# A change to a kernel

A Trainium2 kernel in Tile. Each change is traced through the code before it is run; then its result is given, and at the end why.

## The kernel

This version passes the check below. Parts that the changes do not touch are left out, as marked.

~~~python
import math
from contextlib import ExitStack
from types import SimpleNamespace
import numpy as np
import concourse.bass as bass
import concourse.tile as tile
from concourse import bass_isa, mybir
from concourse._compat import with_exitstack
from concourse.masks import make_identity
F32 = mybir.dt.float32
BF16 = mybir.dt.bfloat16
F32R = mybir.dt.float32r
I32 = mybir.dt.int32
U8 = mybir.dt.uint8
AF = mybir.ActivationFunctionType
ALU = mybir.AluOpType
AX = mybir.AxisListType
PSUM = bass.MemoryType.PSUM
P = 128
B, S, SK, D = 8, 256, 512, 128
H, DH = 16, 8
NT = B * S // P
NEG = -1.0e30
VW = DH + 1
# ... lines 25 to 41 left out
def _rope_tables():
    ar = np.arange(0, DH, 2, dtype=np.float32)
    theta = (np.float32(1.0) / (np.power(np.float32(10000.0), ar) / np.float32(DH))).astype(np.float32)
    at = (np.arange(B, dtype=np.float32)[:, None] * theta[None, :]).astype(np.float32)
    cos, sin = np.cos(at), np.sin(at)
    one = np.concatenate([cos, cos, -sin, sin], -1).astype(np.float32)
# ... lines 48 to 53 left out
def _weights(a):
# ... lines 55 to 101 left out
    fill = lambda m: np.concatenate([m.reshape(32, -1), np.zeros((96, m.size // 32), np.float32)], 0)
# ... lines 103 to 122 left out
def _pack(inputs):
    w = _weights(inputs)
    arrays, at = {}, {}
    for layer, mats in w.items():
# ... lines 127 to 139 left out
def _norm(E, b, engine=None):
    nc = E.nc
    st = E.ln.tile([P, 2, 6], F32, name="ln_st")
    mv = E.ln.tile([P, 2, 2], F32, name="ln_mv")
    for q in range(2):
        nc.vector.bn_stats(st[:, q, :], E.x[:, 2 * b + q, :])
        nc.vector.bn_aggr(mv[:, q, :], st[:, q, :])
    rstd = E.ln.tile([P, 2], F32, name="ln_rstd")
    nc.gpsimd.tensor_scalar(rstd, mv[:, :, 1], EPS, None, ALU.add)
    nc.gpsimd.tensor_tensor(rstd, rstd, E.neg_half[:, :2], ALU.pow)
    z = E.ln.tile([P, 2, D], F32, name="ln_z")
    for q in range(2):
        (engine or nc.vector).tensor_scalar(
            z[:, q, :], E.x[:, 2 * b + q, :], mv[:, q, 0:1], rstd[:, q : q + 1], ALU.subtract, ALU.mult
        )
    return z
def _normed(E, b, z, psum, turn_over=None):
    ps = psum.tile([P, 2, D], F32, tag="g", name="ln_ps")
    for q in range(2):
        if turn_over:
            turn_over(ps[:, q, :], z[:, q, :])
        else:
            E.nc.tensor.transpose(ps[:, q, :], z[:, q, :], E.ident)
    E.nc.scalar.copy(E.xt(b), ps.rearrange("p q t -> p (q t)"))
def _layer_norm(E, b, psum):
    _normed(E, b, _norm(E, b), psum)
def _pipeline(n, first, second, lag=1):
    for i in range(n + lag):
        if i < n:
            first(i)
        if i >= lag:
# ... lines 171 to 270 stand in the diff
            self.v.append(one.tile([P, SK // P, H * VW + 32 - VW], F32, name=f"mh_v{i}"))
            self.k.append(one.tile([P, H // 2, SK], F32R, name=f"mh_k{i}"))
            self.q.append(one.tile([P, H, S], F32R, name=f"mh_q{i}"))
        self.made = 0
    def fills(self):
        fill = self.E.nc.gpsimd.memset
        for q, k, v in zip(self.q, self.k, self.v):
            yield lambda k=k: fill(k[64:, :, :].bitcast(F32), 0.0)
# ... lines 279 to 285 stand in the diff
    def begin(self, layer, keys, bias=True):
        E, nc, W = self.E, self.E.nc, self.E.w(layer)
        self.layer, self.keys, self.bias = layer, keys, bias
        self.n = keys(0).shape[1]
        self.ready = {}
        if bias:
            ps = self.g.tile([P, D], F32, tag="g", name="mh_bps")
            bvt = self.one.tile([P, D], F32, tag="bvt", name="mh_bvt")
            nc.gpsimd.tensor_copy(bvt, W("bv").to_broadcast([P, D]))
            nc.tensor.matmul(ps, bvt, W("wo"), start=True, stop=True)
            self.row = self.one.tile([P, D], F32, tag="row", name="mh_row")
            nc.vector.tensor_tensor(self.row, ps, W("bo"), ALU.add)
    def steps(self, b):
        E, nc, W, n = self.E, self.E.nc, self.E.w(self.layer), self.n
        i, at = self.made % 2, n * (self.made // 2 % (SK // n))
        q, k = self.q.pop(0), self.k[i][:, :, at : at + n]
        self.q.append(q)
        v = self.v[i][:, at // P : (at + n) // P, :]
        self.made += 1
        got = {}
        def project(what, src, m):
            ps = self.g.tile([P, m], F32, tag="g", name=f"mh_{what}ps")
            self.mm(ps, W("w" + what), src, start=True, stop=True)
            full = self.one.tile([P, m], F32, tag=f"{what}f", name=f"mh_{what}f")
            nc.scalar.activation(full, ps, AF.Identity, bias=W("b" + what))
            parts = self.one.tile([P, 2, m], F32R, tag=f"{what}p", name=f"mh_{what}p")
            nc.gpsimd.tensor_copy(parts[:, 0, :], full)
            nc.gpsimd.tensor_tensor(parts[:, 1, :], full, parts[:, 0, :], ALU.subtract)
            got[what] = parts.bitcast(F32)
        def spread_k(j):
            to = k[:64, :, :].bitcast(F32).rearrange("(a j) s n -> j a s n", j=4)
            nc.sync.dma_start(to[j], got["k"][:, (0, 1, 0, 1)[j], :])
        def spread_q(r, j):
            to = q[32 * r : 32 * r + 32, r::2, :].bitcast(F32).rearrange("(d j) s n -> j d s n", j=4)
            nc.sync.dma_start(to[j], got["q"][64 * r : 64 * r + 64, (0, 0, 1, 1)[j], :])
        def values():
            ps = self.g.tile([P, n // P, D], F32, tag="g", name="mh_vps")
            for c in range(n // P):
                self.mm(ps[:, c, :], self.keys(b)[:, c * P : c * P + P], W("wv"), start=True, stop=True)
            to = v[:, :, : H * VW].rearrange("p k (h d) -> p k h d", d=VW)
            nc.scalar.copy(to[:, :, :, :DH], ps.rearrange("p k (h d) -> p k h d", d=DH))
        def rest():
            if self.bias:
                E.pre_add(b, self.row)
            self.ready[b] = SimpleNamespace(q=q, k=k, v=v)
        two = lambda f, g: lambda: (f(), g())
        spread = [lambda j=j: spread_k(j) for j in range(4)]
        spread += [lambda r=r, j=j: spread_q(r, j) for j in range(4) for r in range(2)]
        early = [lambda: project("k", self.keys(b), n), lambda: project("q", E.xt(b), S), rest]
        return early, [two(*spread[i : i + 2]) for i in range(0, 12, 2)], values
    def mm(self, *a, **kw):
        return self.E.tc.keep_in_program_order(self.E.nc.tensor.matmul(*a, **kw))
    def turn_over(self, out, in_):
        return self.E.tc.keep_in_program_order(self.E.nc.tensor.transpose(out, in_, self.E.ident))
    def first(self):
# ... lines 341 to 359 stand in the diff
    now = [0]
    def later(steps, f):
        todo.setdefault(now[0] + steps, []).append(f)
    units, extras = {}, {}
    def maxima(t):
        b, h = divmod(t, H)
        if h == 0 and key_bias:
            extras[b] = key_bias(b)
        if h % 4 == 0:
            u = units[t // 4] = SimpleNamespace(r=ready[b], es={}, extra=extras.get(b))
            u.nm = sm.tile([P, 2, 4], F32, name="mh_nm")
        u = units[t // 4]
        q, k = u.r.q[:TOP, h, :], u.r.k[:TOP, h // 2, :]
        def lowest(at, scores, lowered):
            rest = wk.tile([P, S if causal else n], BF16, name="mh_rest")
            nc.vector.tensor_tensor_reduce(
                rest[:, : scores.shape[1]], scores, lowered, -1.0, -FLOOR, ALU.add, ALU.min, accum_out=at
            )
        col = slice(h % 4, h % 4 + 1)
        if causal:
            ps = ps_a.tile([P, 3 * P], F32, tag="a", name="mh_sps")
            mm(ps[:, :P], q[:, :P], k[:, :P], start=True, stop=True, skip_group_check=True)
            mm(ps[:, P:], q[:, P:], k, start=True, stop=True, skip_group_check=True)
            by = (u.extra or E.causal)[0].rearrange("p i k -> p (i k)")
# ... lines 384 to 386 left out
        for c in range(2):
            ps = ps_a.tile([P, n], F32, tag="a", name="mh_sps")
            mm(ps, q[:, c * P : c * P + P], k, start=True, stop=True, skip_group_check=True)
            if mask is not None:
                lowest(u.nm[:, c, col], ps, mask[0][:, c, :])
            else:
                nc.vector.tensor_reduce(u.nm[:, c, col], ps, AX.X, ALU.max, negate=True)
    def turn(i):
        u = units[i]
        nm = u.nm
        hi = sm.tile([P, 2, 4], F32R, name="mh_hi")
        nc.gpsimd.tensor_copy(hi, nm)
        u.nx = sm.tile([P, 2, 2, 4], F32, name="mh_nx")
        nc.gpsimd.tensor_copy(u.nx[:, :, 0, :], hi)
        nc.gpsimd.tensor_tensor(u.nx[:, :, 1, :], nm, hi, ALU.subtract)
    def turned(i):
        u = units[i]
# ... lines 404 to 458 stand in the diff
            mm(ps[:, c, :], E.xt(b)[:, c * P : c * P + P], W("wg"), start=True, stop=True)
        gates[b] = gp.tile([P, 2, D], F32, name="mh_gates")
        nc.vector.tensor_tensor(gates[b], ps, W("bg").unsqueeze(1).to_broadcast([P, 2, D]), ALU.add)
        nc.scalar.activation(gates[b], gates[b], AF.Sigmoid)
    def combine(i):
        u = units.pop(i)
        b, u4 = divmod(i, 4)
        ops = ps_a.tile([P, S], F32, tag="a", name="mh_ops")
        for kt in range(nk):
            for r in range(4):
                moving = u.es[r, kt]
                at = (4 * u4 + r) * VW
                mm(
                    ops[32 * r : 32 * r + 32, S - moving.shape[1] :], u.r.v[:, kt, at : at + 32], moving,
                    start=kt == 0, stop=kt == nk - 1,
                )
        if u4 % 2 == 0:
            osbs[b] = wk.tile([P, 2, S], F32, name="mh_osb")
        nc.scalar.copy(osbs[b][:, u4 % 2, :], ops)
        if u4 % 2:
            later(slow, lambda: divide(b, u4 // 2))
    def divide(b, s2):
        if s2 == 0:
            outs[b] = wk.tile([P, 2, 4, 4, DH], F32, name="mh_o")
        osb = osbs.pop(b)
        ps = pg.tile([P, 2, 2, 4, 32], F32, tag="g", name="mh_otps")
# ... lines 485 to 493 left out
        for q in range(2):
            nc.vector.tensor_tensor(
                outs[b][:, q, 2 * s2 : 2 * s2 + 2, :, :], ps[:, q, :, :, :DH],
                rs[:, q, :, :].unsqueeze(3).to_broadcast([P, 2, 4, DH]), ALU.mult,
            )
        if s2:
            if gate:
                o = outs[b].rearrange("p q s r d -> p q (s r d)")
                nc.gpsimd.tensor_tensor(o, o, gates.pop(b), ALU.mult)
            later(2 * slow, lambda: finish(b))
    def finish(b):
        o = outs.pop(b).rearrange("p q s r d -> p q (s r d)")
        ps = pg.tile([P, 2, P], F32, tag="g", name="mh_ctps")
        for q in range(2):
            turn_over(ps[:, q, :], o[:, q, :])
        ot = wk.tile([P, 2, P], F32, name="mh_ot")
        nc.scalar.copy(ot, ps)
        later(slow, lambda: project_out(b, ot))
    def project_out(b, ot):
        ps = pg.tile([P, 2, D], F32, tag="g", name="mh_yps")
        for q in range(2):
            mm(ps[:, q, :], ot[:, q, :], W("wo"), start=True, stop=True)
        E.add(b, ps)
        z = _norm(E, b, nc.gpsimd)
# ... lines 518 to 523 stand in the diff
        now[0] = t
        b, h = divmod(t, H)
# ... lines 526 to 543 stand in the diff
            exps(t - lag)
        c = t - lag - 4
        if c % 4 == 0 and 0 <= c < H * B:
            combine(c // 4)
        for f in todo.pop(t, ()):
            f()
# ... lines 550 to 583 stand in the diff
        rt = rp.tile([P, B * 2], I32, name="km_rt")
        nc.sync.dma_start(rt, E.ins["key_mask_t"])
        nc.gpsimd.tensor_scalar(kt.rearrange("p b i -> p (b i)"), rt, 0.0, NEG, ALU.is_equal, ALU.mult)
    cq = pool.tile([P, 3, P], F32, name="km_cq")
    ck = pool.tile([P, 3, P], F32, name="km_ck")
    for c, pattern, cm in ((cq, -1, 1), (ck, 1, -1)):
        nc.gpsimd.memset(c, 0.0)
        for i in (0, 2):
            nc.gpsimd.affine_select(
                out=c[:, i, :], in_=c[:, i, :], compare_op=ALU.is_ge, fill=NEG, base=0,
                pattern=[[pattern, P]], channel_multiplier=cm,
            )
    def key_bias(b):
        mq = mk.tile([P, 3, P], BF16, name="km_q")
        nc.gpsimd.tensor_tensor(mq[:, 0:2, :], cq[:, 0:2, :], kb[:, b, 0:1, :].to_broadcast([P, 2, P]), ALU.add)
        nc.gpsimd.tensor_tensor(mq[:, 2, :], cq[:, 2, :], kb[:, b, 1, :], ALU.add)
        mt = mk.tile([P, 3, P], BF16, name="km_k")
        nc.gpsimd.tensor_scalar(mt[:, 0:2, :], ck[:, 0:2, :], kt[:, b, 0:1], None, ALU.add)
        nc.gpsimd.tensor_scalar(mt[:, 2, :], ck[:, 2, :], kt[:, b, 1:2], None, ALU.add)
        return mq, mt
    return key_bias
def _l3_xattn(E, ctx):
    _heads_attention(E, ctx, causal=True, key_bias=E.key_bias, gate=True)
def _top2(E, pool, v, n, before):
    nc = E.nc
    shape = [P, NT, n, n]
# ... lines 610 to 612 left out
    flat = eq.rearrange("p t a b -> p t (a b)")
# ... lines 614 to 621 left out
def _l0_ffn(E, ctx, pg):
    nc, W = E.nc, E.w("L0_ffn")
    wk = ctx.enter_context(E.tc.tile_pool(name="moe", bufs=2, side="right"))
# ... lines 625 to 627 left out
    with E.tc.tile_pool(name="moe1", bufs=1, side="right") as one:
        ps = pg.tile([P, NT, NE], F32, tag="g", name="moe_rps")
# ... lines 630 to 651 left out
    def up(g, e):
        xt = E.xt2(g)
# ... lines 654 to 665 left out
        ps = pg.tile([P, 4, D], F32, tag="g", name="moe_dps")
# ... lines 667 to 680 left out
    def unit(g):
        acts = {}
        def first(e):
# ... lines 684 to 686 left out
def _l1_attn(E, ctx, pg):
    nc, W = E.nc, E.w("L1_attn")
    one = ctx.enter_context(E.tc.tile_pool(name="ra1", bufs=1, side="right"))
    wk = ctx.enter_context(E.tc.tile_pool(name="ra", bufs=2, side="right"))
    pp = ctx.enter_context(E.tc.tile_pool(name="rap", bufs=3, side="right"))
    scale = DH ** -0.5
# ... lines 693 to 695 left out
    def row(i):
# ... lines 697 to 703 left out
        raw = qk[:, :, i, :].rearrange("p q (h d) -> p q h d", d=DH)
# ... lines 705 to 724 left out
        nc.scalar.activation(sc, sc, AF.Exp, scale=scale)
# ... lines 726 to 745 left out
def _l1_xattn(E, ctx, pg):
    nc, W = E.nc, E.w("L1_xattn")
    wk = ctx.enter_context(E.tc.tile_pool(name="xa", bufs=2, side="right"))
    pe = ctx.enter_context(E.tc.tile_pool(name="xae", bufs=4, side="right"))
    scale = D ** -0.5
    st = {}
    def weigh(b):
        ps = pg.tile([P, S], F32, tag="g", name="xa_qps")
        nc.tensor.matmul(ps, W("wq"), E.xt(b), start=True, stop=True)
        qt = wk.tile([P, S], F32, name="xa_q")
        nc.scalar.activation(qt, ps, AF.Identity, bias=W("bq"))
        ps = pg.tile([P, SK], F32, tag="g", name="xa_kps")
        nc.tensor.matmul(ps, W("wk"), E.keys(b), start=True, stop=True)
        kt = wk.tile([P, SK], F32, name="xa_k")
        nc.scalar.activation(kt, ps, AF.Identity, bias=W("bk"))
        es = []
        for q in range(2):
# ... lines 763 to 768 left out
            sm = pe.tile([P, 1], F32, name="xa_sm")
# ... lines 770 to 772 left out
        ps = pg.tile([P, 4, D], F32, tag="g", name="xa_vps")
# ... lines 774 to 777 left out
        st[b] = es, v
    def apply(b):
        es, v = st.pop(b)
        for q, (e, sm) in enumerate(es):
# ... lines 782 to 793 left out
def _l1_ffn(E, ctx, pg):
    nc, W = E.nc, E.w("L1_ffn")
    one = ctx.enter_context(E.tc.tile_pool(name="rk1", bufs=1, side="right"))
    wk = ctx.enter_context(E.tc.tile_pool(name="rk", bufs=2, side="right"))
# ... lines 798 to 808 left out
    def channels(g):
        mr, mk = mixed.pop((g, 0)), mixed.pop((g, 1))
        ps = pg.tile([P, 512], F32, tag="g", name="rk_kps")
        nc.tensor.matmul(ps, W("wk"), mk, start=True, stop=True)
# ... lines 813 to 815 left out
        ps = pg.tile([P, 4, D], F32, tag="g", name="rk_rps")
# ... lines 817 to 820 left out
        ps = pg.tile([P, 4, D], F32, tag="g", name="rk_ops")
# ... lines 822 to 831 left out
def _l2_attn(E, ctx, pg):
    nc, W = E.nc, E.w("L2_attn")
    wk = ctx.enter_context(E.tc.tile_pool(name="fa", bufs=2))
    scale = DH ** -0.5
    NO = len(OFFS)
    heads = lambda a: a.rearrange("p (h d) -> p h d", d=DH)
    st = {}
    def weigh(t):
        b, half = divmod(t, 2)
        at = slice(half * P, half * P + P)
# ... lines 842 to 845 left out
        ps = pg.tile([P, D], F32, tag="g", name="fa_qps")
# ... lines 847 to 874 left out
        nc.scalar.activation(a, a, AF.Exp, scale=scale)
# ... lines 876 to 880 left out
        st[t] = v[:, :no, :]
# ... lines 882 to 885 left out
        ps = pg.tile([P, P], F32, tag="g", name="fa_tps")
# ... lines 887 to 889 left out
        ps = pg.tile([P, D], F32, tag="g", name="fa_yps")
        nc.tensor.matmul(ps, ot, W("wo"), start=True, stop=True)
# ... lines 892 to 894 left out
    return lambda g: _pipeline(4, lambda i: weigh(4 * g + i), lambda i: apply(4 * g + i))
def _middle(E, names):
    with ExitStack() as last, ExitStack() as scope, ExitStack() as early:
        banks = lambda to, name, bufs, side="left": to.enter_context(
            E.tc.tile_pool(name=name, bufs=bufs, space=PSUM, side=side)
        )
        E.mid_ln = banks(last, "mid_ln", 1)
        mid = banks(scope, "mid_pg", 4, "right")
        moe = banks(early, "moe_pg", 3) if "L0_ffn" in names else None
        units = {}
        for n in names:
            if n != "L2_attn":
                units[n] = MIDDLE[n](E, scope, moe if n == "L0_ffn" else mid)
        for s in range(len(names) + 3):
            for k in reversed(range(len(names))):
                if not 0 <= s - k < 4:
                    continue
                if names[k] == "L2_attn":
                    if s == k:
                        early.close()
                        units["L2_attn"] = _l2_attn(E, last, banks(last, "fa_pg", 3))
                    if s == k + 3:
                        scope.close()
                        E.draining()
                units[names[k]](s - k)
def _l2_ffn(E, ctx):
# ... lines 921 to 927 stand in the diff
        n, w = to.shape[0], to.shape[1]
        u = t[:n, :w]
        engine.tensor_scalar(u, of, inv, 127.0, ALU.mult, ALU.min)
        engine.tensor_scalar(u, u, -128.0, ROUND, ALU.max, ALU.add)
        engine.tensor_scalar(to, u, -ROUND, None, ALU.add)
    def inverse(name, s, n=P):
        inv = one.tile([P, s.shape[1]], F32, name=name)
        nc.vector.reciprocal(inv[:n, :], s[:n, :])
        return inv
    def transposed(to, of):
        n, w = of.shape
        ps = pg.tile([P, P], F32, tag="g", name="qf_tps")
        nc.tensor.transpose(ps[:w, :n], of, E.ident[:n, :n])
        nc.vector.tensor_copy(to, ps[:w, :n])
    wq, ws = {}, {}
    for name in ("gate", "up"):
        s = one.tile([P, 3], F32, name=f"qf_s_{name}")
        wt = one.tile([P, 3, P], BF16, name=f"qf_w_{name}")
        for c, n in IC:
            src = W(name)[:n, c * P : c * P + P]
            nc.vector.tensor_reduce(s[:n, c : c + 1], src, AX.X, ALU.max, apply_absolute_value=True)
# ... lines 949 to 965 left out
    ps = pg.tile([P, P], F32, tag="g", name="qf_srow")
    nc.tensor.matmul(ps, E.ones, diag, start=True, stop=True)
# ... lines 968 to 987 left out
        for to, s in ((sg, ws["gate"]), (su, ws["up"])):
# ... lines 989 to 992 left out
    for g in range(4):
# ... lines 994 to 996 left out
        for c, n in IC:
            pgate = pg.tile([P, 512], F32, tag="g", name="qf_gps")
            nc.tensor.matmul(pgate[:n, :], wq["gate"][:, c, :n], xq, start=True, stop=True)
# ... lines 1000 to 1002 left out
            nc.scalar.activation(si[:n, :], pgate[:n, :], AF.Silu, scale=sg[:n, c : c + 1])
            o = h[:n, c, g, :]
            nc.vector.scalar_tensor_tensor(o, pup[:n, :], su[:n, c : c + 1], si[:n, :], ALU.mult, ALU.mult)
            nc.vector.tensor_reduce(hm[:n, 3 * g + c : 3 * g + c + 1], o, AX.X, ALU.max, apply_absolute_value=True)
# ... lines 1007 to 1009 left out
    for g in range(4):
# ... lines 1011 to 1013 left out
        ps = pg.tile([P, 4, D], F32, tag="g", name="qf_dps")
# ... lines 1015 to 1020 left out
        nc.vector.tensor_tensor(y, ps, srow.unsqueeze(1).to_broadcast([P, 4, D]), ALU.mult)
        for b in range(2):
            E.add(2 * g + b, y[:, 2 * b : 2 * b + 2, :])
            _layer_norm(E, 2 * g + b, pg)
        if g == 0:
            E.draining()
def _l3_ffn(E, ctx):
    nc, W = E.nc, E.w("L3_ffn")
# ... lines 1029 to 1035 stand in the diff
        nc.vector.tensor_scalar(w, W("qw")[:, i * D : i * D + D].bitcast(I32), 1.0 / 7.5, -1.0, ALU.mult, ALU.add)
        w3 = w.rearrange("p (g e) -> p g e", e=16)
        sc = W("scales")[:, i * 8 : i * 8 + 8].unsqueeze(2).to_broadcast([P, 8, 16])
        nc.vector.tensor_tensor(w3, w3, sc, ALU.mult)
        ps = pg.tile([P, D], F32, tag="g", name="lf_wps")
        nc.tensor.matmul(ps, w, E.ident, start=True, stop=False)
        nc.tensor.matmul(
            ps, W("la")[:32, i * D : i * D + D], W("lb")[:32, i * D : i * D + D], start=False, stop=True
        )
        nc.scalar.copy(weff[:, i, :], ps)
    flat = lambda v: v.rearrange("p b t -> p (b t)")
    two = lambda v: v.rearrange("p (b t) -> p b t", b=2)
    h = [E.xt2(g) for g in range(4)]
    def narrow(blk, g):
        ps = pg.tile([P, 4, D], F32, tag="g", name="lf_yps")
# ... lines 1051 to 1055 left out
        nc.vector.tensor_tensor(z, ps, row.unsqueeze(1).to_broadcast([P, 4, D]), ALU.add)
        st = wk.tile([P, 4, 6], F32, name="lf_st")
        mv = wk.tile([P, 4, 2], F32, name="lf_mv")
        for t in range(4):
            nc.vector.bn_stats(st[:, t, :], z[:, t, :])
            nc.vector.bn_aggr(mv[:, t, :], st[:, t, :])
# ... lines 1062 to 1069 left out
    def widen(blk, g):
        ps = pg.tile([P, 512], F32, tag="g", name="lf_zps")
# ... lines 1072 to 1074 left out
        nc.scalar.activation(
            a, ps, AF.Gelu, bias=W("beta")[:, blk : blk + 1], scale=W("gamma")[:, blk : blk + 1]
        )
        ps = pg.tile([P, 512], F32, tag="g", name="lf_ops")
        nc.tensor.matmul(ps, weff[:, 2 * blk + 1, :], a, start=True, stop=True)
        new = hp.tile([P, 2, S], F32, name="lf_h")
# ... lines 1081 to 1083 left out
    def leave(g):
        ps = pg.tile([P, 4, D], F32, tag="g", name="lf_tps")
        for t in range(4):
            nc.tensor.transpose(ps[:, t, :], flat(h[g])[:, t * P : t * P + P], E.ident)
# ... lines 1088 to 1095 left out
            leave(g)
    _pipeline(12, lambda i: narrow(*divmod(i, 4)), second, lag=2)
HEADS = {
    "L0_xattn": lambda E: E.heads.begin("L0_xattn", E.keys),
    "L2_xattn": lambda E: E.heads.begin("L2_xattn", E.keys),
    "L3_attn": lambda E: E.heads.begin("L3_attn", E.xt),
# ... lines 1102 to 1108 stand in the diff
    "L0_ffn": _l0_ffn, "L1_attn": _l1_attn, "L1_xattn": _l1_xattn, "L1_ffn": _l1_ffn, "L2_attn": _l2_attn,
}
@with_exitstack
def kernel_body(ctx: ExitStack, tc: tile.TileContext, ins, at, out, layers=ALL):
    nc = tc.nc
    const = ctx.enter_context(tc.tile_pool(name="const", bufs=1))
    E = SimpleNamespace(nc=nc, tc=tc, ins=ins)
    E.ln = ctx.enter_context(tc.tile_pool(name="ln", bufs=3))
    E.x = const.tile([P, NT, D], F32, name="x")
# ... lines 1118 to 1140 stand in the diff
    E.keys = lambda b: ctx_t[:, b * SK : (b + 1) * SK]
    E.ident = const.tile([P, P], F32, name="ident")
    make_identity(nc, E.ident)
    E.ident16 = const.tile([P, P], BF16, name="ident16")
    nc.vector.tensor_copy(E.ident16, E.ident)
    E.ones = const.tile([P, P], F32, name="ones")
    nc.gpsimd.memset(E.ones, 1.0)
    E.neg_half = const.tile([P, 4], F32, name="neg_half")
    nc.gpsimd.memset(E.neg_half, -0.5)
    causal = const.tile([P, 3, P], BF16, name="causal")
    nc.gpsimd.memset(causal[:, 1, :], 0.0)
    with tc.tile_pool(name="tri", bufs=1) as pool:
        tri = pool.tile([P, P], F32, name="tri")
        nc.gpsimd.memset(tri, 0.0)
        nc.gpsimd.affine_select(
            out=tri, in_=tri, compare_op=ALU.is_ge, fill=NEG, base=0, pattern=[[-1, P]], channel_multiplier=1
        )
        for i in (0, 2):
            nc.gpsimd.tensor_copy(causal[:, i, :], tri)
    E.causal, E.later = (causal,), causal[:, 0, :]
    xts = []
    for g in range(4):
        t = const.tile([P, 2, P + S], F32, name=f"xt{g}")
        nc.gpsimd.memset(t[:, :, :P], 0.0)
        xts.append(t)
    E.xt = lambda b, back=0: xts[b // 2][:, b % 2, P - back : P - back + S]
    E.xt2 = lambda g, back=0: xts[g][:, :, P - back : P - back + S]
    def add(b, y):
        v = E.x[:, 2 * b : 2 * b + 2, :]
        nc.vector.tensor_tensor(v, y, v, ALU.add)
    def pre_add(b, row):
        v = E.x[:, 2 * b : 2 * b + 2, :]
        nc.gpsimd.tensor_tensor(v, v, row.unsqueeze(1).to_broadcast([P, 2, D]), ALU.add)
    oview = out.rearrange("(t p) d -> p t d", p=P)
    def store(b):
        nc.sync.dma_start(oview[:, 2 * b : 2 * b + 2, :], E.x[:, 2 * b : 2 * b + 2, :])
    E.add, E.pre_add, E.store = add, pre_add, store
# ... lines 1178 to 1184 stand in the diff
        E.unfilled = list(E.heads.fills()) if fill else []
    def begin(layer):
        if layer in HEADS and layer not in begun:
            begun.add(layer)
            if not E.heads:
                heads()
            fills, E.unfilled = E.unfilled, []
            for f in fills[:3]:
                f()
            HEADS[layer](E)
# ... lines 1195 to 1226 stand in the diff
            E.key_bias = _l3_masks(E, late)
        with ExitStack() as scope:
# ... lines 1229 to 1234 stand in the diff
def kernel(**inputs):
    import concourse.bacc as bacc
    from concourse.bass_utils import run_bass_kernel_spmd
    arrays, at = _pack(inputs)
    nc = bacc.Bacc("TRN2", target_bir_lowering=False, num_devices=1)
    ins = {
        name: nc.dram_tensor("in_" + name, a.shape, mybir.dt.from_np(a.dtype), kind="ExternalInput").ap()
        for name, a in arrays.items()
    }
    out = nc.dram_tensor("out_x", (B * S, D), F32, kind="ExternalOutput").ap()
    with tile.TileContext(nc) as tc:
        kernel_body(tc, ins, at, out)
    r = run_bass_kernel_spmd(nc, [{"in_" + n: a for n, a in arrays.items()}], core_ids=[0])
    return np.asarray(r.results[0]["out_x"]).reshape(B, S, D)
~~~

## The check

Each version is built for the chip and then run in the instruction-level simulator with its race detector on. The run must end, and the outputs must be finite and agree with the reference within bounds. A version can fail by a data race, a semaphore race, a deadlock, NaN or inf, wrong values, a read of memory that it has not written, or a refusal by the build. The simulator fills memory that was never written with NaN and refuses most reads of bytes that still belong to an earlier tile. Tile gives a tile its slot at its first write; tiles of one tag take their slots in the order in which the code first writes them, while other ready work may be reordered; a deadlock over slots is found when the kernel is built. The race detector takes semaphore waits and drains, with what follows from them, as order. Queue order serves between TensorE's matmuls and transposes, except in the row-tile case below; on another engine it does not order a compute instruction's write after an earlier compute instruction's read, whatever the distance. It also counts as data races, when nothing orders them, two engines on one PSUM bank and 32-partition quadrant, reads included; two matmuls from different row tiles of one tiling mode into one bank and quadrant; and two Pool instructions in which different Q7 cores both read or both write the same 16 partitions, the cores being counted from each operand's start partition. A wait on an engine's compute instruction covers its earlier compute instructions. Most reads of SBUF or PSUM bytes last written under another tensor's name are refused, padding included.

## Change 1, to the kernel above

~~~diff
--- before.py
+++ after.py
@@ -171,100 +171,110 @@
             second(i - lag)
 def _l0_attn(E, ctx):
     nc, W = E.nc, E.w("L0_attn")
-    wk = ctx.enter_context(E.tc.tile_pool(name="la", bufs=2))
-    one = ctx.enter_context(E.tc.tile_pool(name="la1", bufs=1))
-    pw = ctx.enter_context(E.tc.tile_pool(name="la_pw", bufs=2, space=PSUM))
-    pg = ctx.enter_context(E.tc.tile_pool(name="la_pg", bufs=3, space=PSUM))
+    one = ctx.enter_context(E.tc.tile_pool(name="la", bufs=1))
+    wk = ctx.enter_context(E.tc.tile_pool(name="la2", bufs=2))
+    pg, mm, turn_over = E.heads.g, E.heads.mm, E.heads.turn_over
     scale = 64 ** -0.5
     cts = []
     for i in range(2):
-        ct = one.tile([P, 8, P], F32, name=f"la_ct{i}")
+        ct = one.tile([P, 4, P], F32, name=f"la_ct{i}")
         nc.gpsimd.memset(ct, 0.0)
         cts.append(ct)
-    st = {}
     fills = E.heads.fills()
-    def softmaxes(b):
-        next(fills, lambda: None)()
+    bank = lambda shape, name: pg.tile(shape, F32, tag="g", name=name)
+    for b in range(B):
+        for f in (next(fills, None), next(fills, None)) if b < 2 else (next(fills, None),):
+            if f:
+                f()
         E.pre_add(b, W("bo"))
-        qs = wk.tile([P, 2, 16, 64], F32, name="la_q")
+        qs = one.tile([P, 2, 16, 64], F32, name="la_q")
         for q in range(2):
-            ps = pw.tile([P, 16, 64], F32, tag="w", name="la_qps")
-            flat = ps.rearrange("p h d -> p (h d)")
+            e = qs[:, q, :, :]
+            mx = wk.tile([P, 16], F32, name="la_mx")
             for n in range(2):
-                nc.tensor.matmul(
-                    flat[:, n * 512 : n * 512 + 512], E.xt(b)[:, q * P : q * P + P],
+                hs = slice(8 * n, 8 * n + 8)
+                ps = bank([P, 8, 64], "la_qps")
+                mm(
+                    ps.rearrange("p h d -> p (h d)"), E.xt(b)[:, q * P : q * P + P],
                     W("wq")[:, n * 512 : n * 512 + 512], start=True, stop=True,
                 )
-            mx = wk.tile([P, 16], F32, name="la_mx")
-            nc.vector.tensor_reduce(mx, ps, AX.X, ALU.max)
-            e = qs[:, q, :, :]
-            nc.vector.tensor_tensor(e, ps, mx.unsqueeze(2).to_broadcast([P, 16, 64]), ALU.subtract)
+                nc.vector.tensor_reduce(mx[:, hs], ps, AX.X, ALU.max)
+                nc.vector.tensor_tensor(
+                    e[:, hs, :], ps, mx[:, hs].unsqueeze(2).to_broadcast([P, 8, 64]), ALU.subtract
+                )
+                yield
             nc.scalar.activation(e, e, AF.Exp, scale=scale)
             sm = wk.tile([P, 16], F32, name="la_sm")
             nc.vector.tensor_reduce(sm, e, AX.X, ALU.add)
             nc.vector.reciprocal(sm, sm)
             nc.gpsimd.tensor_tensor(e, e, sm.unsqueeze(2).to_broadcast([P, 16, 64]), ALU.mult)
-        ek = wk.tile([P, 8, S], F32, name="la_ek")
+        ek = one.tile([P, 8, S], F32, name="la_ek")
         sums = wk.tile([P, 8], F32, name="la_sums")
         nmx = wk.tile([P, 8], F32, name="la_nmx")
         for c2 in range(4):
-            ps = pg.tile([P, 2, S], F32, tag="g", name="la_kps")
+            ps = bank([P, 2, S], "la_kps")
             for j in range(2):
                 c = 2 * c2 + j
-                nc.tensor.matmul(ps[:, j, :], W("wk")[:, c * P : c * P + P], E.xt(b), start=True, stop=True)
+                mm(ps[:, j, :], W("wk")[:, c * P : c * P + P], E.xt(b), start=True, stop=True)
             nc.vector.tensor_reduce(nmx[:, 2 * c2 : 2 * c2 + 2], ps, AX.X, ALU.max, negate=True)
             for j in range(2):
                 c = 2 * c2 + j
                 nc.scalar.activation(
                     ek[:, c, :], ps[:, j, :], AF.Exp, bias=nmx[:, c : c + 1], accum_out=sums[:, c : c + 1]
                 )
+            yield
         nc.vector.reciprocal(sums, sums)
-        st[b] = qs, ek, sums
-    def combine(b):
-        qs, ek, sums = st.pop(b)
-        ks = one.tile([P, 2, 8, P], F32, name="la_k")
-        for q in range(2):
-            for h in range(2):
-                ps = pg.tile([P, 4, P], F32, tag="g", name="la_tps")
+        kss = []
+        for h in range(2):
+            ks = wk.tile([P, 2, 4, P], F32, tag="k", name="la_k")
+            kss.append(ks)
+            for q in range(2):
+                ps = bank([P, 4, P], "la_tps")
                 for c in range(4):
-                    nc.tensor.transpose(ps[:, c, :], ek[:, 4 * h + c, q * P : q * P + P], E.ident)
-                if h:
-                    nc.scalar.copy(ks[:, q, 4 * h : 4 * h + 4, :], ps)
-                else:
-                    nc.vector.tensor_copy(ks[:, q, 4 * h : 4 * h + 4, :], ps)
-        ct = cts[b % 2]
+                    turn_over(ps[:, c, :], ek[:, 4 * h + c, q * P : q * P + P])
+                (nc.vector.tensor_copy, nc.scalar.copy)[q](ks[:, q, :, :], ps)
+                yield
         qf = qs.rearrange("p q (c h) d -> p q c (h d)", h=2)
-        ps = pw.tile([P, 8, P], F32, tag="w", name="la_cps")
+        for h in range(2):
+            ps = bank([P, 4, P], "la_cps")
+            for c in range(4):
+                for q in range(2):
+                    mm(ps[:, c, :], kss[h][:, q, c, :], qf[:, q, 4 * h + c, :], start=q == 0, stop=q == 1)
+            for r in (slice(0, 64), slice(64, 128)):
+                nc.vector.tensor_tensor(
+                    cts[h][r, :, r], ps[r, :, r],
+                    sums[r, 4 * h : 4 * h + 4].unsqueeze(2).to_broadcast([64, 4, 64]), ALU.mult,
+                )
+            yield
+        gs = []
+        for h in range(2):
+            ps = bank([P, 4, P], "la_gps")
+            for c in range(4):
+                o = (4 * h + c) * P
+                mm(ps[:, c, :], cts[h][:, c, :], W("wo")[:, o : o + P], start=True, stop=True)
+            gs.append(wk.tile([P, 4, P], F32, tag="k", name="la_g"))
+            nc.scalar.copy(gs[h], ps)
+            yield
+        ps = bank([P, P], "la_mps")
         for c in range(8):
-            for q in range(2):
-                nc.tensor.matmul(ps[:, c, :], ks[:, q, c, :], qf[:, q, c, :], start=q == 0, stop=q == 1)
-        for r in (slice(0, 64), slice(64, 128)):
-            nc.vector.tensor_tensor(
-                ct[r, :, r], ps[r, :, r], sums[r, :].unsqueeze(2).to_broadcast([64, 8, 64]), ALU.mult
-            )
-        ps = pw.tile([P, 8, P], F32, tag="w", name="la_gps")
-        for c in range(8):
-            nc.tensor.matmul(ps[:, c, :], ct[:, c, :], W("wo")[:, c * P : c * P + P], start=True, stop=True)
-        gs = one.tile([P, 8, P], F32, name="la_g")
-        nc.scalar.copy(gs, ps)
-        ps = pg.tile([P, P], F32, tag="g", name="la_mps")
-        for c in range(8):
-            nc.tensor.matmul(ps, W("wvt")[:, c * P : c * P + P], gs[:, c, :], start=c == 0, stop=c == 7)
+            mm(ps, W("wvt")[:, c * P : c * P + P], gs[c // 4][:, c % 4, :], start=c == 0, stop=c == 7)
         m = wk.tile([P, P], F32, name="la_m")
         nc.vector.tensor_copy(m, ps)
-        ps = pg.tile([P, 2, P], F32, tag="g", name="la_yps")
+        yield
+        ps = bank([P, 2, P], "la_yps")
         for q in range(2):
-            nc.tensor.matmul(ps[:, q, :], E.xt(b)[:, q * P : q * P + P], m, start=True, stop=True)
+            mm(ps[:, q, :], E.xt(b)[:, q * P : q * P + P], m, start=True, stop=True)
         E.add(b, ps)
-        _layer_norm(E, b, pg)
-        if b == 5:
-            E.draining()
-    _pipeline(B, softmaxes, combine)
+        z = _norm(E, b)
+        yield
+        yield
+        _normed(E, b, z, pg, turn_over)
+        yield b
 class _Heads:
     def __init__(self, E, ctx):
         self.E, nc = E, E.nc
         one = ctx.enter_context(E.tc.tile_pool(name="hd", bufs=1, side="right"))
-        self.g = ctx.enter_context(E.tc.tile_pool(name="hd_g", bufs=1, space=PSUM, side="right"))
+        self.g = ctx.enter_context(E.tc.tile_pool(name="hd_g", bufs=2, space=PSUM, side="right"))
         self.one = one
         self.q, self.k, self.v = [], [], []
         for i in range(2):
@@ -279,7 +289,7 @@
             yield lambda k=k: fill(k[TOP : TOP + 2, :, :].bitcast(F32), 1.0)
             yield lambda q=q, v=v: (fill(q.bitcast(F32), 0.0), fill(v, 1.0))
     def third(self, ctx):
-        pool = ctx.enter_context(self.E.tc.tile_pool(name="hd3", bufs=1))
+        pool = ctx.enter_context(self.E.tc.tile_pool(name="hd3", bufs=1, side="right"))
         q = pool.tile([P, H, S], F32R, name="mh_q2")
         self.E.nc.gpsimd.memset(q.bitcast(F32), 0.0)
         self.q.insert(0, q)
@@ -341,19 +351,20 @@
         early, spread, values = self.steps(0)
         for f in early + spread + [values]:
             f()
-def _heads_attention(E, ctx, causal=False, mask=None, key_bias=None, gate=False):
+def _heads_attention(E, ctx, causal=False, mask=None, key_bias=None, gate=False, guest=None):
     hd, nc, W = E.heads, E.nc, E.w(E.heads.layer)
     n, ready = hd.n, hd.ready
     nk = n // P
     scale = DH ** -0.5
     lag = 12 if causal else 8
     slow = 2 if causal else 1
-    wk = ctx.enter_context(E.tc.tile_pool(name="mh", bufs=2))
-    sm = ctx.enter_context(E.tc.tile_pool(name="mhs", bufs=4))
-    pe = ctx.enter_context(E.tc.tile_pool(name="mhe", bufs=4 if causal else 6))
+    pool = lambda name, bufs: ctx.enter_context(E.tc.tile_pool(name=name, bufs=bufs, side="right"))
+    wk = pool("mh", 2)
+    sm = pool("mhs", 4)
+    pe = pool("mhe", 8 if causal else 10)
     pg = hd.g
     ps_a = ctx.enter_context(E.tc.tile_pool(name="mh_pa", bufs=3, space=PSUM))
-    ps_b = ctx.enter_context(E.tc.tile_pool(name="mh_pb", bufs=2, space=PSUM))
+    ps_b = ctx.enter_context(E.tc.tile_pool(name="mh_pb", bufs=3, space=PSUM))
     mm = hd.mm
     turn_over = hd.turn_over
     todo = {}
@@ -404,55 +415,45 @@
         ps = pg.tile([P, 2, P], F32, tag="g", name="mh_mps")
         for c in range(2):
             turn_over(ps[:8, c, :], u.nx[:, c, :, :].rearrange("p a h -> p (a h)"))
-        m = sm.tile([8, S], F32R, name="mh_m")
+        m = wk.tile([8, S], F32R, name="mh_m")
         nc.scalar.copy(m, ps[:8].rearrange("p c q -> p (c q)"))
         h0 = 4 * (i % 4)
         nc.scalar.dma_start(u.r.q[TOP : TOP + 2, h0 : h0 + 4, :].bitcast(F32), m.bitcast(F32))
     def exps(t):
         u, h = units[t // 4], t % H
         if causal:
-            if h % 2:
-                return
-            ps = ps_b.tile([P, 2, 512], F32, tag="b", name="mh_bsps")
+            ps = ps_b.tile([P, 384], F32, tag="b", name="mh_bsps")
+            if u.extra:
+                mm(ps, E.ident16, u.extra[1], start=True, stop=False, skip_group_check=True)
+            else:
+                mm(
+                    ps.rearrange("p (i q) -> p i q", q=P)[:, 0:3:2, :], E.later,
+                    E.ident16.unsqueeze(1).to_broadcast([P, 2, P]), start=True, stop=False, skip_group_check=True,
+                )
+            for kt in range(2):
+                mm(
+                    ps[:, 256 * kt : 256 + P * kt], u.r.k[:, h // 2, kt * P : kt * P + P],
+                    u.r.q[:, h, kt * P :], start=False, stop=kt == 1, skip_group_check=True,
+                )
+            e = pe.tile([P, 384], F32, tag="e", name="mh_e")
+            nc.scalar.activation(e, ps, AF.Exp, scale=scale)
+            u.es[h % 4, 0], u.es[h % 4, 1] = e[:, :S], e[:, S:]
+            return
+        for kt in range(0, nk, 2):
+            ps = ps_b.tile([P, 2, S], F32, tag="b", name="mh_bsps")
+            if mask is not None:
+                mm(ps, E.ident16, mask[1][:, kt : kt + 2, :], start=True, stop=False, skip_group_check=True)
             for j in range(2):
-                if u.extra:
-                    mm(ps[:, j, :384], E.ident16, u.extra[1], start=True, stop=False, skip_group_check=True)
-                else:
-                    mm(
-                        ps[:, j, :].rearrange("p (i q) -> p i q", q=P)[:, 0:3:2, :], E.later,
-                        E.ident16.unsqueeze(1).to_broadcast([P, 2, P]), start=True, stop=False,
-                        skip_group_check=True,
-                    )
-            for kt in range(2):
-                for j in range(2):
-                    mm(
-                        ps[:, j, 256 * kt : 256 + P * kt], u.r.k[:, h // 2, kt * P : kt * P + P],
-                        u.r.q[:, h + j, kt * P :], start=False, stop=kt == 1, skip_group_check=True,
-                    )
-            e = pe.tile([P, 2, 384], F32, tag="e", name="mh_e")
-            nc.scalar.activation(e, ps[:, :, :384], AF.Exp, scale=scale)
-            for j in range(2):
-                u.es[h % 4 + j, 0], u.es[h % 4 + j, 1] = e[:, j, :S], e[:, j, S:]
-            return
-        ps = ps_b.tile([P, nk, S], F32, tag="b", name="mh_bsps")
-        if mask is not None:
-            for kt in range(0, nk, 2):
                 mm(
-                    ps[:, kt : kt + 2, :], E.ident16, mask[1][:, kt : kt + 2, :], start=True, stop=False,
-                    skip_group_check=True,
+                    ps[:, j, :], u.r.k[:, h // 2, (kt + j) * P : (kt + j + 1) * P], u.r.q[:, h, :],
+                    start=mask is None, stop=True, skip_group_check=True,
                 )
-        for kt in range(nk):
-            mm(
-                ps[:, kt, :], u.r.k[:, h // 2, kt * P : kt * P + P], u.r.q[:, h, :], start=mask is None, stop=True,
-                skip_group_check=True,
-            )
-        e = pe.tile([P, nk, S], F32, tag="e", name="mh_e")
-        nc.scalar.activation(e, ps, AF.Exp, scale=scale)
-        for kt in range(nk):
-            u.es[h % 4, kt] = e[:, kt, :]
+            e = pe.tile([P, 2, S], F32, tag="e", name="mh_e")
+            nc.scalar.activation(e, ps, AF.Exp, scale=scale)
+            u.es[h % 4, kt], u.es[h % 4, kt + 1] = e[:, 0, :], e[:, 1, :]
     outs, osbs, gates = {}, {}, {}
     if gate:
-        gp = ctx.enter_context(E.tc.tile_pool(name="mhg", bufs=2))
+        gp = pool("mhg", 2)
     def gate_of(b):
         ps = pg.tile([P, 2, D], F32, tag="g", name="mh_gps")
         for c in range(2):
@@ -518,6 +519,13 @@
         later(3 * slow, lambda: normed(b, z))
     def normed(b, z):
         _normed(E, b, z, pg, turn_over)
+    normed_already = set(range(B)) if guest is None else {0}
+    credit = [0.0]
+    def visit(rate):
+        credit[0] += rate
+        while credit[0] >= 1:
+            credit[0] -= 1
+            normed_already.add(next(guest, None))
     free = lag + 4
     t, end = 0, H * B + lag + 4
     while t < end or todo:
@@ -526,18 +534,25 @@
         if b + 1 < B:
             if h == 0:
                 early, spread, values = hd.steps(b + 1)
-            if 2 <= h < 5:
-                early[h - 2]()
-            if 0 <= h - (5 if causal else 8) < 6:
-                spread[h - (5 if causal else 8)]()
-            if h == 13:
-                values()
+            if causal:
+                at = {2: early[:1], 3: early[1:2], 4: early[2:], 13: [values]}
+                at.update({5 + i: spread[i : i + 1] for i in range(6)})
+            else:
+                at = {6: early[:1], 8: spread[:1], 9: spread[1:2] + early[1:], 13: spread[5:] + [values]}
+                at.update({10 + i: spread[2 + i : 3 + i] for i in range(3)})
+            if not causal and h == 9:
+                while b + 1 not in normed_already:
+                    visit(1)
+            for f in at.get(h, ()):
+                f()
         if gate and b < B and h == 6:
             gate_of(b)
         if t < H * B:
             maxima(t)
             if t % 4 == 3:
                 turn(t // 4)
+        if guest:
+            visit(2.4 if t < 9 else 1.4)
         if t % 4 == 1 and 4 < t < H * B + 2:
             turned(t // 4 - 1)
         if 0 <= t - lag < H * B:
@@ -550,34 +565,52 @@
         if t == H * (B - 2) + 12 + free:
             E.draining()
         t += 1
-def _l0_xattn(E, ctx):
+def _l0(E, names, given_up):
     nc = E.nc
-    pool = ctx.enter_context(E.tc.tile_pool(name="msk", bufs=1))
-    m = pool.tile([P, 2, SK], BF16, name="mask_b")
-    mt = pool.tile([P, 4, S], BF16, name="mask_t")
-    with E.tc.tile_pool(name="msk_raw", bufs=1) as rp, E.tc.tile_pool(name="msk_ps", bufs=2, space=PSUM) as pp:
-        raw = rp.tile([P, 2, SK], U8, name="mask_raw")
-        nc.sync.dma_start(raw, E.ins["mask"].rearrange("(q p) k -> p q k", p=P))
-        f = rp.tile([P, 2, SK], F32, name="mask_f")
-        nc.vector.tensor_scalar(f, raw, 0.0, NEG, ALU.is_equal, ALU.mult)
-        nc.vector.tensor_copy(m, f)
-        for q in range(2):
-            ps = pp.tile([P, 4, P], F32, tag="m", name="mask_ps")
-            for k in range(4):
-                nc.tensor.transpose(ps[:, k, :], f[:, q, k * P : k * P + P], E.ident)
-            nc.scalar.copy(mt[:, :, q * P : q * P + P], ps)
-    _heads_attention(E, ctx, mask=(m, mt))
+    with ExitStack() as scope, ExitStack() as first:
+        if "L0_xattn" in names:
+            pool = scope.enter_context(E.tc.tile_pool(name="msk", bufs=1, side="right"))
+            m = pool.tile([P, 2, SK], BF16, name="mask_b")
+            mt = pool.tile([P, 4, S], BF16, name="mask_t")
+            with E.tc.tile_pool(name="msk_raw", bufs=1) as rp, E.tc.tile_pool(
+                name="msk_ps", bufs=2, space=PSUM
+            ) as pp:
+                raw = rp.tile([P, 2, SK], U8, name="mask_raw")
+                nc.scalar.dma_start(raw, E.ins["mask"].rearrange("(q p) k -> p q k", p=P))
+                f = rp.tile([P, 2, SK], F32, name="mask_f")
+                nc.gpsimd.tensor_scalar(f, raw, 0.0, NEG, ALU.is_equal, ALU.mult)
+                nc.gpsimd.tensor_copy(m, f)
+                for q in range(2):
+                    ps = pp.tile([P, 4, P], F32, tag="m", name="mask_ps")
+                    for k in range(4):
+                        nc.tensor.transpose(ps[:, k, :], f[:, q, k * P : k * P + P], E.ident)
+                    nc.scalar.copy(mt[:, :, q * P : q * P + P], ps)
+        steps = None
+        if "L0_attn" in names:
+            def steps():
+                yield from _l0_attn(E, first)
+                first.close()
+                given_up()
+            steps = steps()
+            if "L0_xattn" not in names:
+                for _ in steps:
+                    pass
+                return
+            while next(steps) != 0:
+                pass
+        E.begin("L0_xattn")
+        _heads_attention(E, scope, mask=(m, mt), guest=steps)
 def _l2_xattn(E, ctx):
     _heads_attention(E, ctx)
 def _l3_attn(E, ctx):
     _heads_attention(E, ctx, causal=True)
 def _l3_masks(E, ctx):
     nc = E.nc
-    pool = ctx.enter_context(E.tc.tile_pool(name="km", bufs=1))
-    mk = ctx.enter_context(E.tc.tile_pool(name="kmb", bufs=2))
+    pool = ctx.enter_context(E.tc.tile_pool(name="km", bufs=1, side="right"))
+    mk = ctx.enter_context(E.tc.tile_pool(name="kmb", bufs=2, side="right"))
     kb = pool.tile([P, B, 2, P], BF16, name="km")
     kt = pool.tile([P, B, 2], F32, name="km_t")
-    with E.tc.tile_pool(name="km_raw", bufs=1) as rp:
+    with E.tc.tile_pool(name="km_raw", bufs=1, side="right") as rp:
         raw = rp.tile([P, B * S], I32, name="km_raw")
         nc.sync.dma_start(raw, E.ins["key_mask"].to_broadcast([P, B * S]))
         nc.gpsimd.tensor_scalar(kb.rearrange("p b i k -> p (b i k)"), raw, 0.0, NEG, ALU.is_equal, ALU.mult)
@@ -921,7 +954,7 @@
     nc, W = E.nc, E.w("L2_ffn")
     one = ctx.enter_context(E.tc.tile_pool(name="qf1", bufs=1))
     wk = ctx.enter_context(E.tc.tile_pool(name="qf", bufs=2))
-    pg = ctx.enter_context(E.tc.tile_pool(name="qf_pg", bufs=7, space=PSUM))
+    pg = ctx.enter_context(E.tc.tile_pool(name="qf_pg", bufs=6, space=PSUM))
     IC = ((0, P), (1, P), (2, 96))
     def quantise(to, of, inv, engine=nc.vector):
         t = wk.tile([P, 512], F32, name="qf_t")
@@ -1029,7 +1062,7 @@
     one = ctx.enter_context(E.tc.tile_pool(name="lf1", bufs=1))
     wk = ctx.enter_context(E.tc.tile_pool(name="lf", bufs=4))
     hp = ctx.enter_context(E.tc.tile_pool(name="lfh", bufs=8))
-    pg = ctx.enter_context(E.tc.tile_pool(name="lf_pg", bufs=7, space=PSUM))
+    pg = ctx.enter_context(E.tc.tile_pool(name="lf_pg", bufs=6, space=PSUM))
     weff = one.tile([P, 6, D], F32, name="lf_w")
     for i in range(6):
         w = wk.tile([P, D], F32, name="lf_dq")
@@ -1102,7 +1135,7 @@
     "L3_xattn": lambda E: E.heads.begin("L3_xattn", lambda b: E.keys(b)[:, :S], bias=False),
 }
 LAYERS = {
-    "L0_attn": _l0_attn, "L0_xattn": _l0_xattn, "L2_xattn": _l2_xattn, "L2_ffn": _l2_ffn,
+    "L2_xattn": _l2_xattn, "L2_ffn": _l2_ffn,
     "L3_attn": _l3_attn, "L3_xattn": _l3_xattn, "L3_ffn": _l3_ffn,
 }
 MIDDLE = {
@@ -1118,23 +1151,23 @@
     xin = ins["x"].rearrange("(t p) d -> p t d", p=P)
     for b in range(B):
         (nc.sync, nc.scalar)[b % 2].dma_start(E.x[:, 2 * b : 2 * b + 2, :], xin[:, 2 * b : 2 * b + 2, :])
-    big = ctx.enter_context(tc.tile_pool(name="big", bufs=1))
-    small = ctx.enter_context(tc.tile_pool(name="small", bufs=2))
     blocks = {}
-    def load(layer, pool=None):
+    def load(layer, pool, **tag):
         src = ins["w_" + layer]
         n = src.shape[1]
-        if pool:
-            t = pool.tile([P, n], F32, name="w_" + layer)
-        else:
-            t = (big if n > 2048 else small).tile([P, n], F32, tag="w", name="w_" + layer)
+        t = pool.tile([P, n], F32, name="w_" + layer, **tag)
         nc.sync.dma_start(t[:, : n // 2], src[:, : n // 2])
         nc.sync.dma_start(t[:, n // 2 :], src[:, n // 2 :])
         blocks[layer] = t
     def w(layer):
         return lambda name: blocks[layer][:, at[layer, name][0] : sum(at[layer, name])]
     E.w = w
-    load(layers[0])
+    hd = ctx.enter_context(ExitStack())
+    first_w = ExitStack()
+    if "L0_xattn" in layers[:2]:
+        load("L0_xattn", hd.enter_context(tc.tile_pool(name="w_x", bufs=1, side="right")))
+    if layers[0] == "L0_attn":
+        load("L0_attn", first_w.enter_context(tc.tile_pool(name="w_0", bufs=1)))
     ctx_t = const.tile([P, B * SK], F32, name="ctx_t")
     for b in range(0, B, 2):
         nc.scalar.dma_start(ctx_t[:, b * SK : (b + 2) * SK], ins["ctx_t"][:, b * SK : (b + 2) * SK])
@@ -1178,7 +1211,6 @@
     with tc.tile_pool(name="first_ps", bufs=4, space=PSUM) as first:
         for b in range(B):
             _layer_norm(E, b, first)
-    hd = ctx.enter_context(ExitStack())
     begun = set()
     def heads(fill=True):
         E.heads = _Heads(E, hd)
@@ -1195,32 +1227,49 @@
             E.heads.first()
             for f in fills[3:]:
                 f()
-    E.heads = None
+    E.heads, E.begin = None, begin
     if layers[0] == "L0_attn":
         heads(fill=False)
-    late = ctx.enter_context(ExitStack())
+    late, big, small = ctx.enter_context(ExitStack()), ctx.enter_context(ExitStack()), []
     parts, i = [], 0
+    kind = lambda layer: "L0" if layer in ("L0_attn", "L0_xattn") else "middle" if layer in MIDDLE else layer
     while i < len(layers):
         n = 1
-        while layers[i] in MIDDLE and i + n < len(layers) and layers[i + n] in MIDDLE:
+        while i + n < len(layers) and kind(layers[i + n]) == kind(layers[i]):
             n += 1
         parts.append(layers[i : i + n])
         i += n
+    def prefetch(layer):
+        if not small:
+            small.append(ctx.enter_context(tc.tile_pool(name="small", bufs=2)))
+        if layer in ("L0_ffn", "L3_ffn"):
+            load(layer, big.enter_context(tc.tile_pool(name="big", bufs=1)))
+        elif layer:
+            load(layer, small[0], tag="w")
+    if kind(layers[0]) != "L0":
+        prefetch(layers[0])
     for i, part in enumerate(parts):
         layer, following = part[0], parts[i + 1][0] if i + 1 < len(parts) else None
         E.draining = lambda: begin(following)
-        if layer in MIDDLE:
+        if kind(layer) == "L0":
+            def given_up():
+                first_w.close()
+                prefetch(following)
+            _l0(E, part, given_up)
+            if layer != "L0_attn":
+                given_up()
+            continue
+        if kind(layer) == "middle":
             hd.close()
             E.heads = None
             with tc.tile_pool(name="mid_w", bufs=1) as pool:
                 for n in part[1:]:
                     load(n, pool)
-                if following:
-                    load(following)
+                prefetch(following)
                 _middle(E, part)
+            big.close()
             continue
-        if following:
-            load(following)
+        prefetch(following)
         begin(layer)
         if layer == "L3_attn" or (layer == "L3_xattn" and i == 0):
             E.heads.third(late)
@@ -1229,6 +1278,7 @@
             LAYERS[layer](E, scope)
         if layer == "L3_xattn":
             late.close()
+    big.close()
     if layers[-1] != "L3_ffn":
         for b in range(B):
             store(b)
~~~

### Trace

**1. The diff, hunk by hunk.**
- `_l0_attn` becomes a generator. Its pools are `la` (1) and `la2` (2), its banks come from `E.heads.g` (tag "g"), and `la_k` and `la_g` share tag "k". It takes two head fills for `b < 2` and one for later batches.
- `_Heads`: `hd_g` goes from 1 bank to 2; `hd3` moves to the right side.
- `_heads_attention`: gains `guest`; its SBUF pools move right; `mhe` has 8/10 buffers; `mh_pb` has 3 one-bank tiles; `mh_m` moves to `wk`.
- `exps`: one head per call when causal, otherwise two key tiles per bank.
- Main loop: `visit`, `normed_already`, new places for `early`, `spread`, `values`.
- `_l0` runs L0_attn as guest inside L0_xattn. `_l3_masks` pools move right.
- `qf_pg` and `lf_pg` go from 7 to 6.
- `kernel_body`: weight pools `w_x`, `w_0`, `big`, `small`; `prefetch`, `given_up`, `E.begin`, final `big.close()`.

**2. PSUM banks.** In L0 with the guest: `hd_g` 2 + `mh_pa` 3 + `mh_pb` 3 = 8. `msk_ps` (2) closes before `mh_pa` opens. L2_ffn and L3_ffn: 6 + 2 = 8. Each tile stays within 2 KiB: `la_qps` [8,64] fp32 is 2048 bytes, `mh_bsps` [2,256] is 2048, the causal one 1536. The Trainium skill gives 8 banks of 2 KiB per partition, so all fit.

**3. Masked starts in `exps`.** The mask matmul writes both halves with `start=True`; then the two matmuls of `j` use `start=mask is None`, which is False, and add. Without a mask each uses `start=True` on its own columns, and the second clears only bits, not data, and nothing accumulates afterwards. In the causal form without `u.extra`, the mask write covers columns 0:128 and 256:384. Columns 128:256 have cleared bits, so the `kt=0` matmul overwrites there and adds elsewhere. `kt=1` covers 256:384. This is sound.

**4. Slots of the guest.** Could a "g" bank be held over a `yield`? Each `bank(...)` is evacuated before the next `yield`: `la_qps` by the subtract, `la_kps` by two activations, `la_tps` by a copy, `la_cps` by two multiplies, `la_gps` and `la_mps` by a copy each, `la_yps` by `E.add`. No bank crosses. For tag "k", `la_g` 0 takes the slot of `kss[0]`, whose last reader is the `la_cps` loop for h = 0, earlier in the code. `ln_z` has three slots and at most two holders. No cycle appears.

**5. SBUF in L0, in bytes.** const 38944; `ln` 3456; `w_0` about 16896 (four 1024-column blocks and `bo`); `w_x` about 2592; `hd` 70912 plus 10240 of tags; `la` 20480; `la2` 9600; `msk` 4096; `mh` about 12416; `mhs` 512; `mhe` 20480. The sum is about 210624 against about 212,800. It fits by about 2.2 KB, though lines 485–493 and the exact weight widths are left out.

**6. Pace of the guest.** One batch yields 4 + 4 + 4 + 2 + 2 + 1 + 2 + 1 = 20 times. Batch 0 is run before `E.begin`. By t = 8 the credit is 9 × 2.4 = 21.6, so 21 steps, and batch 1 is normalised before h = 9. At t = 25, 44 steps against the 40 needed for batch 2. The `while b + 1 not in normed_already` loop covers any lag, since each `yield b` arrives. The remaining 140 steps end near t = 94, where `first.close()` and `given_up()` run. The left stack then holds `la2`, `la`, `w_0` in closing order. `given_up` runs only once, because `layer` is "L0_attn". No fault here.

**7. Order of residual updates.** `rest` (in `early[1:]`) runs at h = 9, after `normed_already` holds `b + 1`. `E.pre_add` for cross attention therefore follows the guest's normalisation of that batch.

**8. Who fills `q`, `k`, `v` before the first head?** `heads(fill=False)` sets `E.unfilled` to `[]`, so the guest must do all fills. `fills()` yields three per buffer set, in this order: `k[64:]` = 0, `k[TOP:TOP+2]` = 1, then `(fill(q, 0.0), fill(v, 1.0))`. That makes six in all.

The guest's trips: b = 0 takes two, namely both fills of `k0`. b = 1 takes `(q0, v0)` and `k1[64:]`. b = 2 takes `k1[TOP:]`. b = 3 takes `(q1, v1)`.

`while next(steps) != 0: pass` stops at `yield b` with b = 0. At that point `q0` and `v0` are untouched. Then `E.begin("L0_xattn")` takes the empty `E.unfilled`; `fills[:3]` and `fills[3:]` are both empty, and `E.heads.first()` runs `steps(0)`.

**9. What `steps(0)` writes.** `self.q.pop(0)` is `q0`; `self.made % 2` gives `k0`, `v0`. `spread_q(r, j)` writes `q[32 * r : 32 * r + 32, r::2, :]`: partitions 0–31 for even heads and 32–63 for odd heads. Partitions 32–63 of head 0 and 0–31 of head 1 get nothing. `values` writes `to[:, :, :, :DH]` only, so the ninth column of each head in `v0` waits for `fill(v, 1.0)`.

Does the constructor write them? The printed constructor only calls `one.tile`. No earlier memset is printed, and `hd` is opened anew on the right side above `w_x`.

**10. The first reader.** At t = 0 the loop calls `maxima(0)` before `visit`. It takes `q = u.r.q[:TOP, h, :]`. `TOP`'s value is in an omitted line, but `fills` writes `k[64:]` and then rows TOP to TOP + 1, and `spread_k` covers `k[:64]`, so the split rows end at 64. The score matmul `mm(ps, q[:, c * P : c * P + P], k, ...)` contracts over partitions `:TOP` of head 0, 0–63 among them. Partitions 32–63 are still as the simulator left them, NaN. NaN times any `k` is NaN, so every score of head 0 is NaN.

Could the scheduler move the fill ahead? The fill of `q0` is traced later, in the first `visit` at t = 0, and must wait for the read and the spread DMAs that precede it in the code. Tile keeps that order.

**11. Afterwards.** That same `visit` enters batch 1 and runs `fill(q0, 0.0)` and `fill(v0, 1.0)`, which wipes the spread queries and the copied values of batch 0. Heads from 1 on would have zero scores and values of one, so they would be finite but wrong. This comes after the NaN. Batch 1 uses `q1` and `v1`, filled only at batch 3, and has the same fault.

**12. Forecast.** The pools, banks and credits close. Step 8 does not: two fills precede the first use of a set that needs three. This is certain on every schedule. The first thing met is the score matmul of head 0 on unwritten `q0`, which brings NaN into PSUM; the overwritten values come second. Counting it as an unwritten read instead is the nearest alternative, but the simulator's NaN filling makes NaN on the way the likelier form.

Verdict before the run: it produces NaN or inf (chance of passing: 5 in 100).

### Result

The version read memory that it had not written, or went out of bounds.

~~~text
RuntimeError: Attempt to read data for sbuf tensor mh_q0_259 (id: 54) accessed memory that's partially uninitialized
~~~

## Trying a fix

Steps 8 to 10 found this fault. The message's `mh_q0_259` (id: 54) is their `q0`, `self.q[0]`, still partially unwritten when head 0 reads it. The repair must put each buffer set's three fills before that set's first spread; step 11's set 1 is the same slip.

~~~diff
--- before.py
+++ after.py
@@ -184,7 +184,7 @@
     bank = lambda shape, name: pg.tile(shape, F32, tag="g", name=name)
     for b in range(B):
-        for f in (next(fills, None), next(fills, None)) if b < 2 else (next(fills, None),):
-            if f:
-                f()
+        if b < 2:
+            for _ in range(3):
+                next(fills)()
         E.pre_add(b, W("bo"))
         qs = one.tile([P, 2, 16, 64], F32, name="la_q")
~~~

Batch 0 now fills all of `k0`, `q0` and `v0` before `yield 0` and `heads.first()`. Batch 1 fills set 1 in the first `visit`, at t = 0, ahead of its spreads from h = 8. Six fills in two batches exhaust the generator exactly, and no tile or bank is added. The remaining risk is a second fault in the interleaved guest that the early stop hid, such as a race or a bound; the trace's space and bank counts make that less likely. Chance of passing: 85 in 100.

The patched version passed the check.

The run confirms that three fills in batch 0 remove the refusal, and the check met no second fault behind it; the patched version was not run on a chip. The patch cures the reported fault: `k0`, `q0` and `v0` are filled before `first()` spreads into them. For the second set the try's sentence that batch 1 fills set 1 is settled by the printed code. `fills()` walks the live list `self.q`, and `steps(0)` and `steps(1)` have restored its order by then, so that the third fill of batch 1 takes `q1` with `v1`. The pass agrees with the filling of `q1`. What it gives up is the thinner spread of the fills, now three in a row at the head of a batch.

## Why change 1 failed

The rule comes from the code: one head set needs three fills before its first use, because `fills()` yields `k[64:, :, :]`, then `k[TOP : TOP + 2, :, :]`, then `q` together with `v`.

The earlier kernel took one fill per batch, but all six preceded `E.draining()` at `b == 5`, and so the first use of either set. A chip would be harmed (not run): stale rows enter the scores, and the late fill erases spread queries and copied values.

The trace in hindsight. The cause was right, but the predicted form was not. Steps 8 to 10 decided it: two fills against three, then the half-written `q0`. Step 12 is false in "NaN on the way the likelier form": the simulator refused the read itself, so no NaN reached PSUM. Step 10's "every score of head 0 is NaN" falls with it. The stated check already listed a read of memory that the version has not written as a failure of its own.

In the patched version the first set's own three fills precede `first()`, so its late fill of step 11 is gone. Step 11's statement that `q1` is filled at batch 3 takes no account of the rotation of `self.q` but is borne out by the printed code. Step 5's weight widths rested on left-out lines. The patched version's result settles the space doubt for the unchanged pools.

To carry over. When initialising writes are spread over the steps of a generator that another layer now interleaves with, count how many have been issued when the first other write or read of a buffer set is traced, and compare that with the number the set needs. If the generator walks a list that the other layer changes, check also which buffer each later step names.
